# A change to a kernel

A Trainium2 kernel in Tile. Each change is traced through the code before it is run; then its result is given, and at the end why.

## The inputs

The reference program's inputs, by name, type and shape:

~~~text
x: float32 [4, 64, 64, 128]
L0_conv_cv1_w: float32 [64, 64]
L0_conv_cv1_g: float32 [64]
L0_conv_cv1_b: float32 [64]
L0_conv_in_proj_w: float32 [256, 64]
L0_conv_dw_w: float32 [3, 3, 1, 128]
L0_conv_dw_b: float32 [128]
L0_conv_x_proj_w: float32 [4, 36, 128]
L0_conv_dt_w: float32 [4, 128, 4]
L0_conv_dt_b: float32 [4, 128]
L0_conv_A_logs: float32 [512, 16]
L0_conv_Ds: float32 [512]
L0_conv_ln_g: float32 [128]
L0_conv_ln_b: float32 [128]
L0_conv_out_proj_w: float32 [64, 128]
L0_conv_cv2_w: float32 [64, 64]
L0_conv_cv2_g: float32 [64]
L0_conv_cv2_b: float32 [64]
L0_conv_bn0_g: float32 [64]
L0_conv_bn0_b: float32 [64]
L0_conv_c1_w: float32 [3, 3, 64, 64]
L0_conv_c1_b: float32 [64]
L0_conv_bn1_g: float32 [64]
L0_conv_bn1_b: float32 [64]
L0_conv_c2_w: float32 [3, 3, 64, 64]
L0_conv_c2_b: float32 [64]
L0_conv_bn2_g: float32 [64]
L0_conv_bn2_b: float32 [64]
L0_conv_c3_w: float32 [64, 64]
L0_conv_c3_b: float32 [64]
L0_conv_cv_w: float32 [64, 64]
L0_conv_cv_g: float32 [64]
L0_conv_cv_b: float32 [64]
L0_conv_cv3_w: float32 [128, 128]
L0_conv_cv3_g: float32 [128]
L0_conv_cv3_b: float32 [128]
L1_conv_ln1_w: float32 [128]
L1_conv_ln1_b: float32 [128]
L1_conv_in_proj_w: float32 [128, 512]
L1_conv_conv_w: float32 [256, 1, 3, 3]
L1_conv_conv_b: float32 [256]
L1_conv_x_proj_w: float32 [4, 40, 256]
L1_conv_dt_w: float32 [4, 256, 8]
L1_conv_dt_b: float32 [4, 256]
L1_conv_A_log: float32 [1024, 16]
L1_conv_Ds: float32 [1024]
L1_conv_onorm_w: float32 [256]
L1_conv_onorm_b: float32 [256]
L1_conv_out_proj_w: float32 [256, 128]
L1_conv_ln2_w: float32 [128]
L1_conv_ln2_b: float32 [128]
L1_conv_fc1_w: float32 [128, 512]
L1_conv_fc1_b: float32 [512]
L1_conv_fc2_w: float32 [512, 128]
L1_conv_fc2_b: float32 [128]
L2_conv_ln1_w: float32 [128]
L2_conv_ln1_b: float32 [128]
L2_conv_ln2_w: float32 [128]
L2_conv_ln2_b: float32 [128]
L2_conv_rel_pos: float32 [9, 8]
L2_conv_d_w1: float32 [392, 128]
L2_conv_d_b1: float32 [128]
L2_conv_d_w2: float32 [128, 1]
L2_conv_d_b2: float32 [1]
L2_conv_r_w1: float32 [392, 128]
L2_conv_r_b1: float32 [128]
L2_conv_r_w2: float32 [128, 1]
L2_conv_r_b2: float32 [1]
L2_conv_v_w: float32 [128, 128]
L2_conv_v_b: float32 [128]
L2_conv_o_w: float32 [128, 128]
L2_conv_o_b: float32 [128]
L2_conv_eml_gamma: float32 [1]
L2_conv_eml_lam: float32 [1]
L2_conv_eml_bias: float32 [1]
L3_conv_qkv_w: float32 [128, 384]
L3_conv_qkv_b: float32 [384]
L3_conv_proj_w: float32 [128, 128]
L3_conv_proj_b: float32 [128]
L3_conv_rpb: float32 [4, 13, 13]
L3_conv_g1_w: float32 [128, 64]
L3_conv_g1_b: float32 [64]
L3_conv_g2_w: float32 [64, 1]
L3_conv_g2_b: float32 [1]
~~~

## The kernel

This version passes the check below. Parts that the changes do not touch are left out, as marked.

~~~python
from contextlib import ExitStack
import numpy as np
import concourse.bass as bass
import concourse.tile as tile
from concourse import mybir
from concourse.masks import make_identity
F32 = mybir.dt.float32
BF16 = mybir.dt.bfloat16
AF = mybir.ActivationFunctionType
ALU = mybir.AluOpType
AX = mybir.AxisListType
PSUM = bass.MemoryType.PSUM
DRAM = bass.MemoryType.DRAM
P = 128
H = 64
HW = 64
L = HW * HW
T = 512
NCH = L // T
ROWS = T // HW
NS = 16
ND = 4
NG = 16
TS = 1024
HALVES = TS // T
NSTEP = L // TS
EPS = 1e-5
NEG = -1e30
RANKS = (4, 8)
TILES = (1, 2)
def image(t):
    return t.rearrange("p (r w) -> p r w", w=HW)
def chunk(c):
    return slice(c * T, (c + 1) * T)
class Consts:
    def __init__(self, tc, pool, d_gather, d_spread):
        nc = tc.nc
# ... lines 38 to 46 stand in the diff
        make_identity(nc, self.ident)
        self.ones128 = pool.tile([P, P], F32, name="ones128")
        nc.vector.memset(self.ones128, 1.0 / 128.0)
        self.cen128 = pool.tile([P, P], F32, name="cen128")
        nc.vector.tensor_sub(self.cen128, self.ident, self.ones128)
        self.cen256 = pool.tile([P, P], F32, name="cen256")
        self.neg256 = pool.tile([P, P], F32, name="neg256")
        nc.vector.memset(self.neg256, -1.0 / 256.0)
        nc.vector.tensor_add(self.cen256, self.ident, self.neg256)
        self.eps = pool.tile([P, 1], F32, name="eps")
        nc.vector.memset(self.eps, EPS)
class Counted:
    def __init__(self, engine, plan, kind):
        self.engine, self.plan, self.kind = engine, plan, kind
    def __getattr__(self, name):
        call = getattr(self.engine, name)
        kind = self.kind
        def counted(*args, **kw):
            out = kw.get("out", args[0] if args else None)
            if kind == "PE":
                lhs, rhs = args[1:3]
                us = (2.4e-3 if rhs.dtype == F32 else 1.0e-3) * columns(rhs) * columns(lhs) / P
            elif kind == "ACT":
# ... lines 70 to 77 left out
def columns(t):
    return int(np.prod(t.shape[1:]))
# ... lines 80 to 88 left out
        self.at = dict(PE=0.0, ACT=0.0, POOL=0.0)
# ... lines 90 to 99 left out
        self.at = dict(PE=0.0, ACT=0.0, POOL=0.0)
# ... lines 101 to 115 left out
        at = self.at
# ... lines 117 to 165 left out
class ScanWeights:
    def __init__(self, tc, C, pool, layer, d_xp, d_dtw, d_av):
        nc = tc.nc
        self.layer, self.nct, self.rank = layer, TILES[layer], RANKS[layer]
        nct, rank = self.nct, self.rank
        self.nc, self.pool, self.d_xp, self.d_dtw = nc, pool, d_xp, d_dtw
        n = ND * nct * NG
        av = pool.tile([P, n + 2 * ND * nct], F32, name=f"av{layer}")
        nc.sync.dma_start(out=av, in_=d_av)
        self.a = av[:, 0:n]
        nc.scalar.activation(self.a, self.a, AF.Exp)
        nc.vector.tensor_scalar_mul(self.a, self.a, -1.0)
        self.dtb = av[:, n : n + ND * nct].rearrange("p (k t) -> p k t", k=ND)
        ds = av[:, n + ND * nct :].rearrange("p (t k) -> p t k", t=nct)
        self.dsum = pool.tile([P, nct], F32, name=f"dsum{layer}")
        nc.vector.reduce_sum(self.dsum, ds, axis=AX.X)
        self.pick = pool.tile([P, P], F32, name=f"pick{layer}")
        one, two = (C.ident[:, i * H + rank + NS : i * H + rank + 2 * NS] for i in range(2))
        both = [P, NS, P // NS]
        nc.vector.tensor_add(
            self.pick.rearrange("p (n i) -> p n i", n=NS),
            one.unsqueeze(2).to_broadcast(both),
            two.unsqueeze(2).to_broadcast(both),
        )
    def load(self):
        nct, most = self.nct, max(TILES)
        tile = self.pool.tile([P, most * ND * (H + P)], F32, name="xpdt", tag="xpdt", bufs=1)
        self.xp = tile[:, 0 : nct * ND * H].rearrange("p (t k h) -> p t k h", t=nct, k=ND)
        at = most * ND * H
# ... lines 195 to 201 stand in the diff
        self.first = first
        self.x_done = False
        self.xc, self.xdd, self.prepared, self.states, self.y = [], {}, {}, {}, None
        self.steps = [
            (k, c) for k in range(ND) for c in (reversed(range(NSTEP)) if k >= 2 else range(NSTEP))
        ]
NU = ND * NSTEP * NG
AHEAD = 22
class Scans:
    def __init__(self, tc, C, pool, psum, dram, tasks, plan):
# ... lines 212 to 217 stand in the diff
    @staticmethod
    def view(t, k, c, part, parts):
        n = TS // parts
        at = c * TS + part * n
        if k % 2 == 0:
            return image(t[:, at : at + n])
# ... lines 224 to 229 stand in the diff
    def fetch(self, t):
        if t.first:
            t.xc = t.first.xc
            return
        self.plan.flush("side")
        t.xc = [self.pool.tile([P, L], F32, name=f"xc{i}", tag=f"xc{i}", bufs=1) for i in range(t.W.nct)]
        for c in range(NSTEP):
            for i, xc in enumerate(t.xc):
                cols = slice(c * TS, (c + 1) * TS)
                self.nc.sync.dma_start(out=xc[:, cols], in_=t.xcd[i][:, cols])
                yield
    def prepare(self, t, step):
        nc, W, half, post = self.plan, t.W, self.half, self.plan.post
        begin = self.plan.now
        k, c = t.steps[step]
        R = W.rank
        rows = R + 2 * NS
        if t.first is None:
            yield "PE" if W.nct > 1 else "PE ACT"
        xd = self.tile("xd", 2, shape=(P, T))
        if t.first is None:
            xdd = t.xdd[step] = self.dram.tile(
                [rows, TS], F32, name="xdd", tag=f"xdd{W.layer}", bufs=(4, 2 * len(t.steps))[W.layer]
            )
            ps = self.bank()
            for ti in range(W.nct):
                for i in range(HALVES):
                    nc.tensor.matmul(
                        image(ps[i * H : (i + 1) * H, :]),
                        W.xp[:, ti, k, :],
                        self.view(t.xc[ti], k, c, i, HALVES),
                        start=ti == 0,
                        stop=ti == W.nct - 1,
                    )
                if ti + 1 < W.nct:
                    yield "PE ACT" if ti + 2 == W.nct else "PE"
            nc.scalar.copy(xd, ps)
            def store_xd():
                for i in range(HALVES):
                    nc.sync.dma_start(out=xdd[:, half(i)], in_=xd[i * H : i * H + rows, :])
            post("prep", store_xd)
            ready = max(self.plan.done, self.plan.now) + LANDING
            yield "PE ACT"
        else:
            xdd, ready = t.first.xdd[step], begin
            for i in range(HALVES):
                nc.sync.dma_start(out=xd[i * H : i * H + rows, :], in_=xdd[:, half(i)])
            yield "PE ACT", self.plan.now + LANDING
        out = t.prepared[step] = {"xd": xd}
        def repeat():
            out["B"] = self.tile("repB", 2)
            src = bass.AP(xdd.tensor, xdd.offset + R * TS, [[TS, NS], [0, 8], [1, TS]])
            nc.sync.dma_start(out=out["B"], in_=src)
        post("rep", repeat, max(begin + 5 * UNIT, ready))
        bias = W.dtb[:, k, t.ct : t.ct + 1]
        delta, low = self.tile("delta", 1), self.tile("low", 1)
        for i in range(HALVES):
# ... lines 287 to 294 stand in the diff
            nc.scalar.activation(low[:, half(i)], ps, AF.Abs, bias=bias)
            nc.scalar.activation(delta[:, half(i)], ps, AF.Relu, bias=bias)
            yield "PE ACT" if i + 1 < HALVES else "ACT"
        nc.scalar.activation(low, low, AF.Exp, scale=-1.0)
        yield "ACT"
        nc.scalar.activation(low, low, AF.Ln, bias=1.0)
        yield "POOL"
        nc.gpsimd.tensor_add(delta, delta, low)
        yield "ACT POOL"
        parts = self.tile("parts", 1, shape=(P, 3, TS), dtype=BF16)
        nc.scalar.copy(parts[:, 0, :], delta)
        nc.gpsimd.tensor_mul(image(low), image(delta), self.view(t.xc[t.ct], k, c, 0, 1))
        yield "POOL"
        t.x_done = step == len(t.steps) - 1
        dud = out["du"] = self.dram.tile([P, TS], F32, name="dud", tag="dud", bufs=3)
        post("prep", lambda: nc.sync.dma_start(out=dud, in_=low))
        nc.gpsimd.tensor_sub(delta, delta, parts[:, 0, :])
        yield "ACT"
        nc.scalar.copy(parts[:, 1, :], delta)
        yield "POOL"
# ... lines 315 to 321 stand in the diff
        for i in range(12):
            j, part = divmod(i, 3)
            post("rep", lambda part=part, j=j: own(part, j), begin + (9 + 0.7 * i) * UNIT)
        yield ""
    def unit(self, u):
        n, i = divmod(u, NU)
        step, g = divmod(i, NG)
        i, jj, j = g // 8, g % 8 // 2, g % 2
        j += 2 * i
        t = self.tasks[n]
        return t, step, jj, j, 4 * j + jj
    def load(self, u):
        t, step, jj, j, g = self.unit(u)
        if g == 0:
            self.plan.flush("prep")
        dud = t.prepared[step]["du"]
        dub = self.live["dub", u] = self.tile("dub", 5)
        src = bass.AP(dud.tensor, dud.offset + 8 * g * TS, [[0, NS], [TS, 8], [1, TS]])
        self.nc.sync.dma_start(out=dub, in_=src)
    def times_b(self, u):
        t, step, jj, j, g = self.unit(u)
        if u % 2 == 0:
            self.live["h", u // 2] = self.tile("h", 3, shape=(P, 2, TS))
        dbu = self.live["h", u // 2][:, u % 2, :]
        self.nc.gpsimd.tensor_mul(dbu, self.live.pop(("dub", u)), t.prepared[step]["B"])
    def decay(self, u):
        t, step, jj, j, g = self.unit(u)
        dp = t.prepared[step]["delta"]
        da = self.live["da", u] = self.psum.tile([P, TS], F32, name="da", tag="da", bufs=2)
        for i in range(HALVES):
            cols = self.half(i)
            self.nc.tensor.matmul(da[:, cols], self.C.spread[:, jj, :], dp[:, j, cols], start=True, stop=True)
        at = (t.steps[step][0] * t.W.nct + t.ct) * NG + g
        self.nc.scalar.activation(da, da, AF.Exp, scale=t.W.a[:, at : at + 1])
    def scan(self, u):
        nc = self.nc
        t, step, jj, j, g = self.unit(u)
        way = slice(None, None, -1) if t.steps[step][0] >= 2 else slice(None)
        da, pair = self.live.pop(("da", u)), self.live["h", u // 2]
        h = pair[:, u % 2, :]
        nc.vector.tensor_tensor_scan(
            h[:, way],
            da[:, way],
            h[:, way],
            0.0 if step % NSTEP == 0 else t.states[step - 1][:, u % NG : u % NG + 1],
            ALU.mult,
            ALU.add,
        )
        if u % 2:
            hc = self.live["hc", u // 2] = self.tile("hc", 2, shape=(P, 2, TS))
            nc.vector.tensor_mul(hc, pair, t.prepared[step]["C"].unsqueeze(1).to_broadcast([P, 2, TS]))
    def save(self, p):
        t, step, jj, j, g = self.unit(2 * p)
        pair = self.live.pop(("h", p))
        i = 2 * p % NG
        if i == 0:
            t.states[step] = self.tile("state", 2, shape=(P, NG))
        if step % NSTEP < NSTEP - 1:
            end = 0 if t.steps[step][0] >= 2 else TS - 1
            self.nc.scalar.copy(t.states[step][:, i : i + 2], pair[:, :, end])
# ... lines 382 to 390 stand in the diff
    @staticmethod
    def part(t, k, c, b):
        y = t[:, b * L // 2 : (b + 1) * L // 2]
        if k % 2 == 0:
            return y[:, c * T : (c + 1) * T]
        n = TS // HW
        return y.rearrange("p (r w) -> p w r", w=HW)[:, c * n : (c + 1) * n, :]
    @staticmethod
    def like_part(ps, k):
        return ps if k % 2 == 0 else ps.rearrange("p (w r) -> p w r", r=HW // 2)
    def sum_so_far(self, u):
        t, step, jj, j, g = self.unit(u)
        k, c = t.steps[step]
        b = u % NG // 8
        yps = self.live["yps"] = self.psum.tile([P, T], F32, name="yps", tag="yps", bufs=1)
        if k == 0:
            if step == 0 and b == 0:
                t.skip = self.tile("skip", 1, shape=(P, P))
                self.nc.vector.tensor_scalar_mul(t.skip, self.C.ident, t.W.dsum[:, t.ct : t.ct + 1])
            for i in range(HALVES):
                self.nc.tensor.matmul(
                    image(yps[i * H : (i + 1) * H, :]),
                    t.skip[:, b * H : (b + 1) * H],
                    self.view(t.xc[t.ct], k, c, i, HALVES),
# ... lines 415 to 417 left out
        else:
            self.nc.tensor.matmul(
                self.like_part(yps, k), self.C.ident, self.part(t.y, k, c, b), start=True, stop=False
            )
    def add_up(self, p):
        hc = self.live.pop(("hc", p))
        for v in range(2):
            t, step, jj, j, g = self.unit(2 * p + v)
            for i in range(HALVES):
                at = i * H + 32 * v
# ... lines 428 to 430 left out
                else:
                    rhs = hc[:, v, :].rearrange("p (r i l) -> p r i l", i=HALVES, l=ROWS)[:, :, i, :]
                    out = out.rearrange("p (r l) -> p r l", l=ROWS)
                self.nc.tensor.matmul(out, self.C.gather[jj], rhs, start=False, stop=jj == 3)
    def keep(self, u):
        nc = self.nc
        t, step, jj, j, g = self.unit(u)
# ... lines 438 to 441 left out
        nc.scalar.copy(self.part(t.y, k, c, b), self.like_part(self.live.pop("yps"), k))
        if step < len(t.steps) - 1:
            return
        for i in range(HALVES):
            for v in range(2):
                at, to = i * H + 32 * v, b * H + 32 * v
# ... lines 448 to 450 left out
    def run(self, between):
        total = NU * len(self.tasks)
        first = self.tasks[0]
        first.W.load()
        for _ in self.fetch(first):
            pass
        for _ in self.prepare(first, 0):
# ... lines 458 to 460 left out
        for u in range(-7, total):
# ... lines 462 to 486 left out
            if rest == 0 and 0 < ahead < total // NG:
                n, step = divmod(ahead, NU // NG)
                if step == 0 and self.tasks[n].W is not self.tasks[n - 1].W:
                    self.tasks[n].W.load()
                if step == 0 and fetched < n:
                    fetch, fetched = self.fetch(self.tasks[n]), n
                    for _ in range(self.tasks[n].W.nct):
                        next(fetch, None)
                pieces = Lane(self.plan, "prep", self.prepare(self.tasks[n], step))
            n, step = divmod(ahead + 1, NU // NG)
            if step == 0 and fetched < n < len(self.tasks) and self.tasks[n - 1].x_done:
                fetch, fetched = self.fetch(self.tasks[n]), n
            next(fetch, None)
            while (pieces.count < rest - 4 or pieces.fits()) and pieces.step():
                pass
            if u >= 0:
                n, i = divmod(u, NU)
                if self.later:
                    self.later.pop(0)()
                between(n, i)
            if 0 <= u + 6 < total:
                self.load(u + 6)
        self.add_up(total // 2 - 1)
        self.save(total // 2 - 1)
        self.keep(total - 1)
        while self.later:
            self.later.pop(0)()
class Side:
    def __init__(self, tc, C, pool, psum, dram, x_in, d0, d1, plan):
        self.tc, self.nc, self.C = tc, plan, C
# ... lines 517 to 522 stand in the diff
            nc.vector.tensor_add(self.fold, self.fold, C.ident[:, 32 * i : 32 * i + 32])
        self.x0 = x_in
        nb = x_in.shape[0]
        self.x1 = dram.tile([nb, P, L], F32, name="x1")
        self.x2 = dram.tile([nb, P, L], F32, name="x2")
        self.d0a, self.d0b, d_v0 = d0
        self.v0 = self.tile("v0", tag="v0", shape=(P, d_v0.shape[1]))
        nc.sync.dma_start(out=self.v0, in_=d_v0)
        d_wa, d_wb, d_v1 = d1
        self.v1 = self.tile("v1", tag="v1", shape=(P, d_v1.shape[1]))
        nc.sync.dma_start(out=self.v1, in_=d_v1)
        v = self.v0
        self.cv12g, self.cv12b, self.bn0g, self.bn0b = (v[:, i : i + 1] for i in range(4))
        self.c3b, self.cvg, self.cvb, self.cv3g, self.cv3b, self.lng, self.lnb = (v[:, i : i + 1] for i in range(10, 17))
        self.dwb0, self.dww0 = v[:, 17:21], v[:, 21:33]
        self.cb = self.tile("cb", shape=(P, 2))
        self.bn12g = [v[:, i : i + 1] for i in (5, 8)]
        for i in range(2):
            bias, g, b = (v[:, 4 + 3 * i + j : 5 + 3 * i + j] for j in range(3))
            nc.vector.scalar_tensor_tensor(self.cb[:, i : i + 1], bias, g, b, ALU.mult, ALU.add)
        v = self.v1
        ln1w, ln1b, ln2w, ln2b, self.fc2b = (v[:, i : i + 1] for i in range(5))
        fc1b = v[:, 5:9]
# ... lines 546 to 548 left out
        self.bias1 = self.tile("bias1", tag="bias1", shape=(P, 8))
        self.w1a = dram.tile([P, 512], F32, name="w1a")
        self.w1b = dram.tile([P, 1280], F32, name="w1b")
        ps = self.bank()
# ... lines 553 to 558 left out
        ps = self.bank()
# ... lines 560 to 568 left out
        for b in range(nb):
            for layer in range(2):
                for ct in range(TILES[layer]):
                    key = layer, b, ct
                    self.xcd[key] = dram.tile([P, L], F32, name=f"xcd{layer}{b}{ct}")
                    self.yd[key] = dram.tile([P, L], F32, name=f"yd{layer}{b}{ct}")
                    self.xid[key] = dram.tile([P, L], F32, name=f"xid{layer}{b}{ct}")
                    self.szd[key] = dram.tile([P, L], F32, name=f"szd{layer}{b}{ct}")
            self.catd[b] = dram.tile([H, L], F32, name=f"catd{b}")
            self.ld[b] = [dram.tile([H, L], F32, name=f"ld{b}{i}") for i in range(2)]
    def tile(self, name, tag=None, shape=(P, T), bufs=1):
        tag = tag or name
        if tag == "o":
            self.turn += 1
            tag = self.output()
        if tag in self.storing:
            self.flush()
        return self.pool.tile(list(shape), F32, name=name, tag=tag, bufs=bufs)
# ... lines 587 to 602 left out
    def weights(self, src):
        self.flush()
        wt = self.tile("wts", shape=(P, 1280))[:, 0 : src.shape[1]]
        self.nc.sync.dma_start(out=wt, in_=src)
        return wt
    def act(self, out, in_, func, **kw):
        self.nc.scalar.activation(out, in_, func, **kw)
        if self.nc.running:
            self.nc.scalar.preload_act_table_set("natural_log_exp_and_others")
    def fetch(self, name, src):
        t = self.tile(name, bufs=2)
        self.nc.sync.dma_start(out=t, in_=src)
        self.landed = self.nc.now + LANDING
        return t
    @staticmethod
    def across(d, row, rows, c):
        return bass.AP(d.tensor, d.offset + row * L + c * T, [[T, P // rows], [L, rows], [1, T]])
    def tap(self, ps, lhs, pad, row, dx, **kw):
        out, at = slice(max(1 - dx, 0), min(HW + 1 - dx, HW)), slice(max(dx - 1, 0), min(HW - 1 + dx, HW))
        self.nc.tensor.matmul(image(ps)[:, :, out], lhs, pad[:, row : row + ROWS, at], **kw)
    def rows(self, pad, part, src, first, count):
        nc = self.nc
        a, b = max(first, 0), min(first + count, HW)
        if a > first:
            nc.gpsimd.memset(pad[part, 0 : a - first, :], 0.0)
# ... lines 628 to 637 stand in the diff
        return tiles, start
    def depthwise(self, w, bias, src, dst):
# ... lines 640 to 650 stand in the diff
            for dy in range(3):
                self.rows(pad, slice(dy * n, (dy + 1) * n), src[i * n : (i + 1) * n], half * HW // 2 + dy - 1, HW // 2)
        tiles, start = self.halves(load)
        for m in range(8):
            i, half = divmod(m, 2)
            pad, landed = tiles.pop()
            yield "PE", landed
            ps = self.bank()
# ... lines 659 to 665 stand in the diff
                    start(m + 1)
                yield "PE" if dx != 2 else self.when("TAB", "o")
            o = self.tile("o")
            self.act(o, ps, AF.Silu, bias=bias[:, i : i + 1])
            self.store("o", self.across(dst, i * n, n, 4 * half), o)
    def conv(self, w, src):
        lo, hi = slice(0, H), slice(H, P)
        yield "SP"
        self.flush()
        def load(pad, half):
            self.rows(pad, hi, src, half * HW // 2 - 1, HW // 2 + 2)
            self.rows(pad, lo, src, half * HW // 2, HW // 2)
        tiles, start = self.halves(load)
        for c in range(0, NCH, 2):
            if c % 4 == 0:
                pad, landed = tiles.pop()
                if c == 0:
                    start(1)
# ... lines 684 to 693 stand in the diff
        C, ps = self.C, self.bank()
        if len(xs) == 1:
            self.nc.tensor.matmul(ps, C.cen128, xs[0], start=True, stop=True)
        else:
            for n, x in enumerate(xs):
                self.nc.tensor.matmul(ps, C.cen256 if n == i else C.neg256, x, start=n == 0, stop=n == 1)
        return ps
    def norm(self, xs, out, then):
        nc, C = self.nc, self.C
        ds, sqs = [], []
        for i in range(len(xs)):
            ps = self.centered(xs, i)
            yield "ACT"
            d = self.tile(f"d{i}")
            nc.scalar.copy(d, ps)
            ds.append(d)
            if len(xs) == 1:
                sq = self.tile("sq")
                nc.scalar.activation(sq, ps, AF.Square)
                sqs.append(sq)
            yield "ACT" if i + 1 == len(xs) > 1 else "PE"
        if len(xs) > 1:
            for x, d in zip(xs, ds):
# ... lines 717 to 719 left out
        ps = self.bank()
# ... lines 721 to 726 left out
        nc.scalar.activation(rs, ps, AF.Ln, bias=C.eps, scale=1.0 / len(xs))
# ... lines 728 to 733 left out
    def pre0(self, b):
        self.before = True
        nc = self.nc
        wt = self.weights(self.d0a[:, 0 : 3 * P])
        cv12, inp = wt[:, 0:P], wt[0:H, P : 3 * P]
        lo, hi = slice(0, H), slice(H, P)
        x = self.fetch("x", self.x0[b, :, chunk(0)])
        for c in range(NCH):
# ... lines 742 to 751 left out
            nc.gpsimd.tensor_scalar(l[hi], rl[hi], self.bn0g[hi], self.bn0b[hi], ALU.mult, ALU.add)
# ... lines 753 to 758 left out
            self.store("sq", self.ld[b][0][:, chunk(c)], l[hi])
# ... lines 760 to 767 left out
    def convs(self, b):
        self.before = True
# ... lines 770 to 772 left out
        c3, cw = wt[:, 0:H], wt[:, H:].rearrange("p (n t c) -> p n t c", n=2, t=6)
        lo, hi = slice(0, H), slice(H, P)
        for i in range(2):
            for item in self.conv(cw[:, i], self.ld[b][i]):
# ... lines 777 to 783 left out
                if i == 0:
                    self.store(tag, self.across(self.ld[b][1], 0, H, c), l)
# ... lines 786 to 789 left out
                for half in (lo, hi):
# ... lines 791 to 794 left out
                self.store("o", self.across(self.catd[b], 0, H, c), o)
                yield "PE"
    def post0(self, b):
        self.before = False
        nc = self.nc
        lo, hi = slice(0, H), slice(H, P)
        wt = self.weights(self.d0b)
        cv, outp, cv3 = wt[lo, 0:H], wt[:, H : 2 * H], wt[:, P : 2 * P]
        y = self.fetch("x", self.yd[0, b, 0][:, chunk(0)])
        yield "PE", self.nc.now + FOUR_LANDING
        for c in range(NCH):
# ... lines 806 to 826 left out
            nc.tensor.matmul(ps[hi, :], cv, r[lo], start=True, stop=True)
            yield "TAB"
            self.act(cat[hi], ps[hi, :], AF.Silu, scale=self.cvg[hi], bias=self.cvb[hi])
# ... lines 830 to 839 left out
    def pre1(self, b):
        self.before = True
# ... lines 842 to 870 left out
        for ct in range(2):
            yield from self.depthwise(self.dww1[:, ct, :], self.dwb1[:, ct, :], self.xid[1, b, ct], self.xcd[1, b, ct])
    def post1(self, b, chunks=range(NCH), wt=None):
        self.before = False
# ... lines 875 to 878 left out
        def start(c):
            big = self.tile("big", shape=(P, 4, T))
            for ct in range(2):
                nc.sync.dma_start(out=big[:, ct, :], in_=self.yd[1, b, ct][:, chunk(c)])
            for ct in range(2):
                nc.sync.dma_start(out=big[:, 2 + ct, :], in_=self.szd[1, b, ct][:, chunk(c)])
            self.landed = nc.now + FOUR_LANDING
            return [big[:, i, :] for i in range(2)], [big[:, i, :] for i in range(2, 4)]
        ys, szs = start(chunks[0])
        yield "PE", self.landed
        for c in chunks:
# ... lines 890 to 892 left out
            for ct, n in enumerate(ns):
                nc.scalar.activation(n, n, AF.Identity, scale=self.onw[:, ct : ct + 1], bias=self.onb[:, ct : ct + 1])
                yield "POOL"
                nc.gpsimd.tensor_mul(n, n, szs[ct])
                yield "ACT" if ct == 0 else "PE"
            ps = self.bank()
            for ct, n in enumerate(ns):
                nc.tensor.matmul(ps, outp[:, ct, :], n, start=ct == 0, stop=ct == 1)
# ... lines 901 to 909 left out
            hid = self.tile("hid", "big", (P, 4, T))
# ... lines 911 to 930 left out
class Aside(Side):
    def __init__(self, side, n, spans, bank):
        self.__dict__.update(side.__dict__)
        self.storing, self.free = set(), {}
        parts = [span[:, i * T : (i + 1) * T] for span in spans for i in range(NCH)]
        big, parts = n * NCH // 2, parts[NCH:]
        self.big = spans[0][:, big * T : (big + 4) * T].rearrange("p (i t) -> p i t", i=4)
        self.parts, self.turn, self.own_bank = dict(), 0, bank
        names = ("d0", "d1", "sq", "x2", "o", "x", "x'")
        for i, name in enumerate(names):
            self.parts[name] = parts[n * len(names) + i]
    def tile(self, name, tag=None, shape=(P, T), bufs=1):
        tag = tag or name
        if tag == "big":
            return self.big
        if bufs == 2:
            self.turn += 1
            tag += "'" * (self.turn % 2)
        return self.parts[tag]
# ... lines 950 to 959 left out
    at = {which: n for n, which in enumerate(scans)}
    side = [(name, b, at.get(after, -1), at.get(before, len(scans))) for name, b, after, before in side]
    return scans, side
def scan_layers(tc, C, nb, x_in, d0, s0, d1, s1, out):
    nc = tc.nc
    with ExitStack() as es:
# ... lines 966 to 975 left out
        for n, (layer, b) in enumerate(groups):
            first = None
            for ct in range(TILES[layer]):
                xcd = [side.xcd[layer, b, i] for i in range(TILES[layer])]
                t = Task(Ws[layer], b, ct, first, xcd, side.yd[layer, b, ct])
# ... lines 981 to 1008 left out
        with tc.manual_schedule():
            for _ in side.pre0(0):
# ... lines 1011 to 1017 left out
            lanes = [side] + [
                Aside(side, n, spans, bank)
                for n, bank in enumerate(
                    lambda name=name, bufs=bufs: psum.tile([P, TS], F32, name=name, tag=name, bufs=bufs)[:, 0:T]
# ... lines 1022 to 1028 left out
PW = HW + 2
HR = HW // 2 + 2
class Edges:
    def __init__(self, tc, C, es, nb, x_in, x_out, d_w, d_rel, d_v):
        self.nc, self.C, self.x_in, self.x_out = tc.nc, C, x_in, x_out
        nc = self.nc
        wp = es.enter_context(tc.tile_pool(name="l2w", bufs=1))
# ... lines 1036 to 1038 left out
        w = wp.tile([P, d_w.shape[1]], F32, name="w")
# ... lines 1040 to 1044 left out
        v = wp.tile([P, d_v.shape[1]], F32, name="v")
# ... lines 1046 to 1069 left out
        ps = self.bank()
# ... lines 1071 to 1080 left out
        ps = self.bank()
# ... lines 1082 to 1084 left out
        fold = wp.tile([P, 32], F32, name="fold")
        nc.vector.tensor_copy(fold, C.ident[:, 0:32])
        for j in range(1, 4):
            nc.vector.tensor_add(fold, fold, C.ident[:, 32 * j : 32 * j + 32])
        row = wp.tile([P, 1], F32, name="row")
        nc.vector.reduce_sum(row, fold[:, 0:NB], axis=AX.X)
        self.mass = wp.tile([P, P], F32, name="mass")
        nc.vector.memset(self.mass, 0.0)
        for j in range(4):
            part = slice(32 * j, 32 * j + 32)
            nc.vector.tensor_copy(self.mass[part, part], row[part].to_broadcast([32, 32]))
# ... lines 1096 to 1108 left out
        for t in self.vals:
            nc.vector.tensor_copy(t.rearrange("p h w -> p (h w)"), vb.to_broadcast([P, HR * PW]))
# ... lines 1111 to 1114 left out
    def tile(self, name, bufs=1, shape=(P, T)):
        return self.pool.tile(list(shape), F32, name=name, tag=name, bufs=bufs)
    def statistics(self, b, c):
        nc, C, at = self.nc, self.C, {}
# ... lines 1119 to 1133 left out
        ps = self.bank()
        self.nc.tensor.matmul(ps, self.C.ones128, sq, start=True, stop=True)
        self.nc.scalar.copy(out, ps)
    def project(self, b, c):
# ... lines 1138 to 1142 left out
        def part(i):
            ps = self.bank()
            nc.tensor.matmul(ps, self.wnei[:, i, :], n, start=True, stop=True)
            self.rows(self.near[i][s], 1 + r * ROWS, image(ps), i)
            if c == 4:
                self.rows(self.near[i][0], HR - 1, image(ps)[:, 0:1, :], i)
        return [scale] + [lambda i=i: part(i) for i in range(2)]
    def rows(self, pad, first, some, i):
        to = pad[:, first : first + some.shape[1], 1 : 1 + HW]
        self.nc.scalar.activation(to, some, AF.Identity, bias=self.inb[:, i : i + 1])
    def values(self, b, s):
        def part(c, rows, first):
            ps = self.bank()
            n = self.norm[b % 2][:, c, rows.start * HW : rows.stop * HW]
            ps = ps[:, 0 : n.shape[1]]
            self.nc.tensor.matmul(ps, self.vw, n, start=True, stop=True)
            self.rows(self.vals[s], first, image(ps), 2)
        pieces = [lambda r=r: part(4 * s + r, slice(0, ROWS), 1 + r * ROWS) for r in range(4)]
        edge = (4, slice(0, 1), HR - 1) if s == 0 else (3, slice(ROWS - 1, ROWS), 0)
        return pieces + [lambda: part(*edge)]
# ... lines 1163 to 1165 left out
    def edges(self, b, s, side):
# ... lines 1167 to 1180 left out
        for n in range(steps):
# ... lines 1182 to 1190 left out
            dy, dx = divmod(t, 3)
            hids = []
            for pair in range(2):
                hid = self.tile("hid", 6, (P, 2, T))
                row = 2 * ROWS * pair + dy
                nc.vector.tensor_add(
                    hid.rearrange("p i (r w) -> p (i r) w", w=HW),
                    cen[pair].rearrange("p i (r w) -> p (i r) w", w=HW),
                    self.near[m][s][:, row : row + 2 * ROWS, dx : dx + HW],
# ... lines 1200 to 1255 left out
    def roots(self, logs):
        for rows in logs:
            self.nc.scalar.activation(rows, rows, AF.Ln, bias=self.C.eps)
        for rows in logs:
            self.nc.scalar.activation(rows, rows, AF.Exp, scale=-0.5)
    def gather(self, b, s, half, alone=False):
# ... lines 1262 to 1264 left out
        spread = {}
        def load(t):
            gd = half["gd"]
            spread[t] = self.tile("spread", 2, (P, 4, T))
            src = bass.AP(gd.tensor, gd.offset + t * T, [[0, P], [32 * T, 4], [1, T]])
            nc.sync.dma_start(out=spread[t], in_=src)
        def gate(t, pair):
            if pair == 0 and t + 1 < NB:
                load(t + 1)
            dy, dx = divmod(t, 3)
            js = slice(2 * pair, 2 * pair + 2)
            acc = half["acc"][:, js, :]
            part = acc if t == 0 else self.tile("part", 2, (P, 2, T))
            row = 2 * pair * ROWS + dy
            nc.vector.tensor_mul(
                part.rearrange("p i (r w) -> p (i r) w", w=HW),
                spread[t][:, js, :].rearrange("p i (r w) -> p (i r) w", w=HW),
                self.vals[s][:, row : row + 2 * ROWS, dx : dx + HW],
            )
            if t:
                (nc.vector if alone and pair else nc.gpsimd).tensor_add(acc, acc, part)
# ... lines 1286 to 1317 left out
def staggered(chunks):
    pieces = [chunk[0] for chunk in chunks[:1]]
    for i, (_, center, square, _) in enumerate(chunks):
# ... lines 1321 to 1328 left out
def merged(a, b):
    mixed = sorted([(i / len(a), 0, i) for i in range(len(a))] + [(i / len(b), 1, i) for i in range(len(b))])
    return [(a, b)[which][i] for _, which, i in mixed]
def layer2(tc, C, nb, x_in, x_out, d_w, d_rel, d_v, beside):
    with ExitStack() as es:
# ... lines 1334 to 1341 left out
        with tc.manual_schedule():
# ... lines 1343 to 1347 left out
            for b in range(nb):
                for s in range(2):
# ... lines 1350 to 1366 left out
                    if halves:
                        ahead = merged(E.gather(*halves[-1]), ahead)
# ... lines 1369 to 1373 left out
            run(E.gather(*last, alone=True))
# ... lines 1375 to 1382 left out
def first_key_row(t):
    return min(max(2 * t - 3, 0), HW - NKR)
def window_masks():
    m = np.full((P, len(CASES), NKR * HW), NEG, np.float32)
    for i, t in enumerate(CASES):
        for q in range(P):
            r, c = 2 * t + q // HW, q % HW
            r0 = min(max(r - KS // 2, 0), HW - KS) - first_key_row(t)
            c0 = min(max(c - KS // 2, 0), HW - KS)
            m[q, i].reshape(NKR, HW)[r0 : r0 + KS, c0 : c0 + KS] = 0.0
    return m
class Attention:
    NH, HD, LEAD = 4, 32, 2
    def __init__(self, tc, C, es, nb, x_in, y_out, d_w, d_v, d_b, lines, d_mask):
# ... lines 1397 to 1399 left out
        wp = es.enter_context(tc.tile_pool(name="l3w", bufs=1))
# ... lines 1401 to 1404 left out
        w = wp.tile([P, d_w.shape[1]], F32, name="w")
# ... lines 1406 to 1408 left out
        v = wp.tile([P, d_v.shape[1]], F32, name="v")
# ... lines 1410 to 1421 left out
        nc.vector.tensor_copy(vbs, vb.to_broadcast([P, P]))
        ps = self.bank()
# ... lines 1424 to 1426 left out
        self.bias = [wp.tile([P, self.NH, NKR * HW], F32, name=f"bias{i}") for i in range(len(CASES))]
    def bring_bias(self, i):
        nc, t = self.nc, CASES[i]
        mask = self.work.tile([P, NKR * HW], F32, name="mask", tag="mask", bufs=1)
        nc.sync.dma_start(out=mask, in_=self.d_mask[:, i, :])
        for h in range(self.NH):
            for r in range(2):
                dist = first_key_row(t) - (2 * t + r) + KS
                src = bass.AP(
                    self.lines.tensor,
                    self.lines.offset + (h * ND2 + dist) * HW * P + HW - 1,
                    [[P - 1, HW], [HW * P, NKR], [1, HW]],
                )
                nc.sync.dma_start(
                    out=self.bias[i][r * HW : (r + 1) * HW, h, :].rearrange("p (k w) -> p k w", w=HW),
# ... lines 1442 to 1457 left out
    def project(self, b, c):
# ... lines 1459 to 1484 left out
        def values(name, rows):
            ps = self.bank()
            for i, row in enumerate(rows):
                if row >= 0:
                    nc.tensor.matmul(
                        ps[:, i * P : (i + 1) * P], x[:, row * HW : row * HW + P], self.vw, start=True, stop=True
                    )
            v = im[name] = self.one.tile([P, 4, P], F32, name=name, tag=name)
            at = slice(sum(row < 0 for row in rows), 4)
# ... lines 1494 to 1505 left out
    def scores(self, n):
# ... lines 1507 to 1510 left out
        for h in range(self.NH):
            ch = slice(h * self.HD, (h + 1) * self.HD)
            self.nc.tensor.matmul(
                sps[:, h, :], q[ch], im["k"][ch, base * HW : (base + NKR) * HW], start=True, stop=True
# ... lines 1515 to 1547 left out
    def weigh(self, n):
# ... lines 1549 to 1551 left out
        for j in range(4):
            name, i = self.values(t, j)
            for h in range(self.NH):
                ch = slice(h * self.HD, (h + 1) * self.HD)
                self.nc.tensor.matmul(d[ch, 3, :], im[name][:, i, ch], st[:, h, j, :], start=j == 0, stop=j == 3)
    def one_over(self, n):
# ... lines 1558 to 1560 left out
        nc.gpsimd.tensor_copy(wide, total.unsqueeze(2).to_broadcast([P, self.NH, self.HD]))
# ... lines 1562 to 1583 left out
    def run(self):
# ... lines 1585 to 1598 left out
        for n in range(total + 4):
# ... lines 1600 to 1628 left out
            for _ in range(-(-len(pieces) // left)):
                pieces.pop(0)()
ND2 = 2 * KS + 1
def bias_lines(nc, pool, dram, d_rpb):
# ... lines 1633 to 1635 left out
        nc.sync.dma_start(out=line[h * ND2 + 1 : h * ND2 + 14, 57:70], in_=d_rpb[h])
    lines = dram.tile([4 * ND2, HW, P], F32, name="lines")
    def spread():
        nc.sync.dma_start(out=lines, in_=line.unsqueeze(1).to_broadcast([4 * ND2, HW, P]))
    return lines, spread
def layer3(tc, C, nb, x_in, y_out, *d):
    with ExitStack() as es:
        with tc.manual_schedule():
            Attention(tc, C, es, nb, x_in, y_out, *d).run()
def cols(*arrays):
    out = []
    for a in arrays:
        a = np.asarray(a)
        a = a.reshape(a.shape[0], -1)
        if a.shape[0] < P:
            a = np.concatenate([a, np.zeros((P - a.shape[0], a.shape[1]), a.dtype)])
        out.append(a)
    return np.ascontiguousarray(np.concatenate(out, 1))
def halves(a):
    a = np.asarray(a)
    return np.swapaxes(a.reshape(-1, P, *a.shape[1:]), 0, 1)
def scan_arrays(x_proj, dt_w, dt_b, a_log, d):
    nk, rows, di = x_proj.shape
# ... lines 1659 to 1665 stand in the diff
    gather = np.zeros((P, 4, 32), np.float32)
# ... lines 1667 to 1673 stand in the diff
    return np.tile(a.reshape(4, 32).T, (4, 1))
def folded_taps(a):
    return np.transpose(a.reshape(4, 32, 3, 3), (2, 1, 0, 3)).reshape(96, 12)
def pack1(p):
    return (
        cols(p["in_proj_w"]),
        cols(halves(p["out_proj_w"]), p["fc1_w"], halves(p["fc2_w"])),
        cols(
            p["ln1_w"], p["ln1_b"], p["ln2_w"], p["ln2_b"], p["fc2_b"],
            halves(p["fc1_b"]),
            halves(p["onorm_w"]), halves(p["onorm_b"]),
            *(folded_bias(a) for a in p["conv_b"].reshape(2, P)),
            *(folded_taps(a) for a in p["conv_w"].reshape(2, P, 9)),
        ),
    )
def pack0(p):
    def low(a):
        return np.concatenate([np.zeros_like(a), a])
    def shuffled(a):
        return np.swapaxes(a.reshape(2, 64, *a.shape[1:]), 0, 1).reshape(a.shape)
    cv12 = np.zeros((P, P), np.float32)
    cv12[H:, :H] = p["cv1_w"].T
    cv12[:H, H:] = p["cv2_w"].T
    def paired(a):
        w = np.transpose(a.reshape(3, 3, H, H), (0, 2, 1, 3))
        return np.concatenate([both(w[1], w[0]), low(w[2])], 1)
    def both(one, two):
        return np.concatenate([one, two])
# ... lines 1702 to 1714 left out
def pack2(p):
    def everywhere(a):
        return np.broadcast_to(a.reshape(1, 1), (P, 1))
    return dict(
# ... lines 1719 to 1721 left out
        rel=np.ascontiguousarray(
            np.concatenate([p["d_w1"][384:], p["r_w1"][384:], p["rel_pos"].T], 1)
# ... lines 1724 to 1730 left out
def pack3(p):
    return dict(
        w=cols(p["qkv_w"], p["proj_w"], p["g1_w"]),
        v=cols(
            p["qkv_b"][0:P], p["qkv_b"][P : 2 * P], np.broadcast_to(p["g2_b"].reshape(1, 1), (P, 1)),
            p["qkv_b"][2 * P :], p["g1_b"], p["g2_w"],
        ),
        b=np.ascontiguousarray(np.broadcast_to(p["proj_b"], (P, P))),
        rpb=p["rpb"],
        mask=window_masks(),
    )
def layers(tc, nb, x_in, y_out, units, d0, s0, d1, s1, d2, d3):
    with ExitStack() as es:
        const = es.enter_context(tc.tile_pool(name="const", bufs=1))
        dram = es.enter_context(tc.tile_pool(name="between", bufs=1, space=DRAM))
        C = Consts(tc, const, *units)
        d_w3, d_v3, d_b3, d_rpb, d_mask = d3
        lines, spread_lines = bias_lines(tc.nc, const, dram, d_rpb)
        x2 = dram.tile([nb, P, L], F32, name="x2")
        scan_layers(tc, C, nb, x_in, d0, s0, d1, s1, x2)
        x3 = dram.tile([nb, P, L], F32, name="x3")
        layer2(tc, C, nb, x2, x3, *d2, spread_lines)
        layer3(tc, C, nb, x3, y_out, d_w3, d_v3, d_b3, lines, d_mask)
def kernel(**inputs):
    import concourse.bacc as bacc
    from concourse.bass_utils import run_bass_kernel_spmd
# ... lines 1757 to 1763 stand in the diff
        arrays[name] = np.ascontiguousarray(a)
        return nc.dram_tensor(name, a.shape, mybir.dt.from_np(a.dtype), kind="ExternalInput").ap()
    def own(i):
        prefix = f"L{i}_conv_"
        return {n[len(prefix) :]: a for n, a in inputs.items() if n.startswith(prefix)}
    x_in = load("x", np.transpose(x.reshape(nb, L, P), (0, 2, 1)))
    p0, p1 = own(0), own(1)
    weights = [
        selectors(),
        pack0(p0),
        scan_arrays(p0["x_proj_w"], p0["dt_w"], p0["dt_b"], p0["A_logs"], p0["Ds"]),
        pack1(p1),
        scan_arrays(p1["x_proj_w"], p1["dt_w"], p1["dt_b"], p1["A_log"], p1["Ds"]),
        tuple(pack2(own(2)).values()),
        tuple(pack3(own(3)).values()),
    ]
    weights = [[load(f"w{i}_{j}", a) for j, a in enumerate(group)] for i, group in enumerate(weights)]
    y_out = nc.dram_tensor("out_dram", (nb, L, P), F32, kind="ExternalOutput").ap()
    with tile.TileContext(nc) as tc:
        layers(tc, nb, x_in, y_out, *weights)
    r = run_bass_kernel_spmd(nc, [arrays], core_ids=[0])
    return r.results[0]["out_dram"].reshape(x.shape)
~~~

## The check

Each version is built for the chip and then run in the instruction-level simulator with its race detector on. The run must end, and the outputs must be finite and agree with the reference within bounds. A version can fail by a data race, a semaphore race, a deadlock, NaN or inf, wrong values, a read of memory that it has not written, or a refusal by the build. The simulator fills memory that was never written with NaN and refuses most reads of bytes that still belong to an earlier tile. Tile gives a tile its slot at its first write; tiles of one tag take their slots in the order in which the code first writes them, while other ready work may be reordered; a deadlock over slots is found when the kernel is built. The race detector takes semaphore waits and drains, with what follows from them, as order. Queue order serves between TensorE's matmuls and transposes, except in the row-tile case below; on another engine it does not order a compute instruction's write after an earlier compute instruction's read, whatever the distance. It also counts as data races, when nothing orders them, two engines on one PSUM bank and 32-partition quadrant, reads included; two matmuls from different row tiles of one tiling mode into one bank and quadrant; and two Pool instructions in which different Q7 cores both read or both write the same 16 partitions, the cores being counted from each operand's start partition. A wait on an engine's compute instruction covers its earlier compute instructions. Most reads of SBUF or PSUM bytes last written under another tensor's name are refused, padding included.

## Change 1, to the kernel above

~~~diff
--- before.py
+++ after.py
@@ -38,9 +38,9 @@
         gather = pool.tile([P, 56], F32, name="gather")
         nc.sync.dma_start(out=gather, in_=d_gather)
         self.gather = [gather[:, 24 - 8 * jj : 56 - 8 * jj] for jj in range(4)]
-        self.spread = pool.tile([96, 4, P], BF16, name="spread")
+        self.spread = pool.tile([P, 4, P], BF16, name="spread")
         with tc.tile_pool(name="spread32", bufs=1) as tmp:
-            spread = tmp.tile([96, 4, P], F32, name="spread32")
+            spread = tmp.tile([P, 4, P], F32, name="spread32")
             nc.sync.dma_start(out=spread, in_=d_spread)
             nc.vector.tensor_copy(self.spread, spread)
         self.ident = pool.tile([P, P], F32, name="ident")
@@ -195,7 +195,7 @@
         self.dtw = tile[:, at : at + ND * nct * P].rearrange("p (k c) -> p k c", k=ND)
         self.nc.sync.dma_start(out=self.xp, in_=self.d_xp)
         for i in range(HALVES):
-            self.nc.sync.dma_start(out=self.dtw[i * H : i * H + self.rank], in_=self.d_dtw)
+            self.nc.sync.dma_start(out=self.dtw[i * H : (i + 1) * H], in_=self.d_dtw)
 class Task:
     def __init__(self, W, b, ct, first, xcd, yd):
         self.W, self.b, self.ct, self.xcd, self.yd = W, b, ct, xcd, yd
@@ -212,6 +212,8 @@
         self.tc, self.nc, self.C, self.plan = tc, tc.nc, C, plan
         self.pool, self.psum, self.dram, self.tasks = pool, psum, dram, tasks
         self.live, self.later = {}, []
+        for _ in range(2):
+            self.nc.vector.memset(self.parts()[96:P], 0.0)
     @staticmethod
     def half(i):
         return slice(i * T, (i + 1) * T)
@@ -224,6 +226,8 @@
         return t.rearrange("p (h w) -> p w h", w=HW)[:, at // HW : (at + n) // HW, :]
     def tile(self, name, bufs, tag=None, shape=(P, TS), dtype=F32):
         return self.pool.tile(list(shape), dtype, name=name, tag=tag or name, bufs=bufs)
+    def parts(self):
+        return self.tile("dp", 2, shape=(P, 4, TS), dtype=BF16)
     def bank(self):
         self.plan.holder = "prep"
         return self.psum.tile([P, T], F32, name="ms", tag="ms", bufs=1)
@@ -287,8 +291,8 @@
             ps = self.bank()
             nc.tensor.matmul(
                 ps,
-                W.dtw[i * H : i * H + R, k, t.ct * P : (t.ct + 1) * P],
-                xd[i * H : i * H + R, :],
+                W.dtw[i * H : (i + 1) * H, k, t.ct * P : (t.ct + 1) * P],
+                xd[i * H : (i + 1) * H, :],
                 start=True,
                 stop=True,
             )
@@ -315,7 +319,7 @@
         nc.gpsimd.tensor_sub(parts[:, 2, :], delta, parts[:, 1, :])
         def own(part, j):
             if j == part == 0:
-                out["delta"] = self.tile("dp", 2, shape=(96, 4, TS), dtype=BF16)
+                out["delta"] = self.parts()
             nc.sync.dma_start(
                 out=out["delta"][32 * part : 32 * part + 32, j, :], in_=parts[32 * j : 32 * j + 32, part, :]
             )
@@ -382,9 +386,8 @@
     def bring_c(self, u):
         t, step, jj, j, g = self.unit(u)
         c = t.prepared[step]["C"] = self.psum.tile([P, TS], F32, name="C", tag="C", bufs=1)
-        rows = t.W.rank + 2 * NS
         for i in range(HALVES):
-            at = slice(i * H, i * H + rows)
+            at = slice(i * H, (i + 1) * H)
             self.nc.tensor.matmul(
                 c[:, self.half(i)], t.W.pick[at, :], t.prepared[step]["xd"][at, :], start=True, stop=True
             )
@@ -517,6 +520,8 @@
         self.storing, self.free, self.turn, self.before = set(), {}, 0, True
         self.pool, self.psum, self.dram = pool, psum, dram
         nc = self.nc
+        for _ in range(2):
+            nc.vector.memset(self.pad(), 0.0)
         self.fold = self.tile("fold", shape=(P, 32))
         nc.vector.tensor_copy(self.fold, C.ident[:, 0:32])
         for i in range(1, 4):
@@ -628,10 +633,12 @@
         if b < first + count:
             nc.gpsimd.memset(pad[part, b - first : count, :], 0.0)
         nc.sync.dma_start(out=pad[part, a - first : b - first, :], in_=image(src)[:, a:b, :])
+    def pad(self):
+        return self.tile("pad", shape=(P, HW // 2 + 2, HW), bufs=2)
     def halves(self, load):
         tiles = []
         def start(n):
-            pad = self.tile("pad", shape=(P, HW // 2 + 2, HW), bufs=2)
+            pad = self.pad()
             load(pad, n)
             tiles.append((pad, self.nc.now + ROWS_LANDING))
         start(0)
@@ -640,11 +647,11 @@
         nc, n = self.nc, 32
         yield "SP POOL"
         self.flush()
-        diag = self.tile("diag", "big", (3 * n, 12, n))
+        diag = self.tile("diag", "big", (P, 12, n))
         nc.gpsimd.tensor_mul(
             diag,
-            self.fold[0 : 3 * n].unsqueeze(1).to_broadcast([3 * n, 12, n]),
-            w[0 : 3 * n].unsqueeze(2).to_broadcast([3 * n, 12, n]),
+            self.fold.unsqueeze(1).to_broadcast([P, 12, n]),
+            w.unsqueeze(2).to_broadcast([P, 12, n]),
         )
         def load(pad, m):
             i, half = divmod(m, 2)
@@ -659,7 +666,7 @@
             for dx in (1, 0, 2):
                 for j in range(4):
                     self.tap(
-                        ps[j * n : (j + 1) * n, :], diag[:, 3 * i + dx, :], pad[0 : 3 * n], j * ROWS,
+                        ps[j * n : (j + 1) * n, :], diag[:, 3 * i + dx, :], pad, j * ROWS,
                         dx, start=dx == 1, stop=dx == 2,
                     )
                 if dx == 1 and m + 1 < 8:
@@ -684,10 +691,9 @@
             yield "PE", landed
             ps = self.bank()
             for t, (dy, dx) in enumerate(((0, 1), (0, 0), (0, 2), (2, 0), (2, 1), (2, 2))):
-                part = hi if dy else slice(0, P)
                 for j, half in enumerate((lo, hi)):
                     row = (c % 4 + j) * ROWS + dy
-                    self.tap(ps[half, :], w[part, dx + 3 * (dy > 0), :], pad[part], row, dx, start=t == 0, stop=t == 5)
+                    self.tap(ps[half, :], w[:, dx + 3 * (dy > 0), :], pad, row, dx, start=t == 0, stop=t == 5)
                 yield "PE" if t < 5 else self.when("ACT", f"d{c // 2 % 2}")
             yield c, ps
     def centered(self, xs, i):
@@ -1659,7 +1665,7 @@
     a = np.transpose(a_log.reshape(nk, di // 8, 8, NS), (3, 2, 0, 1)).reshape(P, nk * di // 8)
     return (
         np.ascontiguousarray(halves(np.transpose(np.pad(x_proj, ((0, 0), (0, H - rows), (0, 0))), (2, 0, 1)))),
-        np.ascontiguousarray(np.transpose(dt_w, (2, 0, 1))),
+        np.ascontiguousarray(np.pad(np.transpose(dt_w, (2, 0, 1)), ((0, H - dt_w.shape[2]), (0, 0), (0, 0)))),
         cols(a, np.swapaxes(halves(dt_b.T), 1, 2), halves(d.reshape(nk, di).T)),
     )
 def selectors():
@@ -1667,7 +1673,8 @@
     for p in range(P):
         for jj in range(4):
             gather[p, jj, 8 * jj + p % 8] = 1.0
-    spread = np.tile(np.transpose(gather, (2, 1, 0)), (3, 1, 1))
+    spread = np.tile(np.transpose(gather, (2, 1, 0)), (4, 1, 1))
+    spread[96:] = 0.0
     gather = np.concatenate([gather[:, 3, :], np.zeros((P, 24), np.float32)], 1)
     return gather, np.ascontiguousarray(spread)
 def folded_bias(a):
@@ -1757,7 +1764,7 @@
     inputs = {name: np.asarray(a) for name, a in inputs.items()}
     x = inputs["x"]
     nb = x.shape[0]
-    nc = bacc.Bacc("TRN2", target_bir_lowering=False, num_devices=1)
+    nc = bacc.Bacc("TRN2", target_bir_lowering=False, num_devices=1, dynamic_dma_scratch_size=1024)
     arrays = {}
     def load(name, a):
         name = f"in_{name}_dram"
~~~

### Trace

1. Hunks in order.
- `Consts`: `self.spread` and `spread32` grow from 96 to 128 partitions.
- `ScanWeights.load`: the `dtw` DMA fills `H` = 64 rows per half instead of `rank` rows (tag `xpdt`).
- `Scans.__init__`: two new tiles of tag `dp`, each memset on partitions 96:128 only.
- `Scans.parts`: new helper, tag `dp`, bufs 2, shape (128, 4, 1024) bf16.
- `prepare`: the dt matmul reads 64 rows of `dtw` and `xd` instead of `R`.
- `own`: `out["delta"]` comes from `self.parts()`.
- `bring_c`: reads 64 rows of `pick` and `xd` instead of `rows`.
- `Side.__init__`: two new tiles of tag `pad`, memset whole.
- `Side.pad`, `halves`: helper for the same tag, bufs 2, shape unchanged.
- `depthwise`: `diag` on 128 partitions; the taps read all of `pad`.
- `conv`: all taps read 128 partitions of `w` and `pad`.
- `scan_arrays`: `dt_w` zero-padded to 64 rows.
- `selectors`: `spread` tiled four times, rows 96: zeroed.
- `kernel`: `dynamic_dma_scratch_size=1024`.

2. `spread`. The host array is `np.transpose(gather, (2, 1, 0))`, shape (32, 4, 128), tiled to (128, 4, 128). The DMA and the `tensor_copy` cover all 128 partitions of tiles of the same shape. Bytes per partition do not change, and the matmul in `decay` gets 128 rows on both operands.

3. `dtw`. `np.transpose(dt_w, (2, 0, 1))` is (rank, 4, di); the pad adds `H - dt_w.shape[2]` rows, where `dt_w.shape[2]` is the rank, giving (64, 4, di). The two DMAs write partitions 0:64 and 64:128 of `self.dtw`. Every row that the dt matmul reads from `dtw` is written by `load`.

4. `pad` in `Side.__init__`. Two tiles take the two slots and are memset; nothing reads them, so they are released after the memset and no slot cycle arises from them. Each later `self.pad()` is a new tile. The zeros were written to the earlier tiles.

5. `pad` in `depthwise`. `halves` calls `start(0)`, which makes a new tile and runs `load`: `self.rows(pad, slice(dy * n, (dy + 1) * n), ...)` for dy = 0, 1, 2 with n = 32. That writes partitions 0:32, 32:64, 64:96, rows 0:32. For m = 0 (i = 0, half = 0): dy = 0 has first = -1, so row 0 is memset and rows 1:32 come by DMA; dy = 1 and 2 fill rows 0:32 by DMA. For m = 7 (half = 1): dy = 2 has first = 33, b = 64, rows 0:31 by DMA and row 31 by memset. No trip touches partitions 96:128. The tap now reads `pad[:, row : row + ROWS, at]` on all 128 partitions; the first is dx = 1, j = 0, rows 0:8. Who wrote partitions 96:128 of this tile? Nobody. Those bytes were last written by the memset tile or by a `conv` tile in the same slot, and the check refuses most reads of bytes that still belong to an earlier tile. The zero weights in `diag` do not matter, since the read itself is refused.

6. `diag`. `self.fold` is (128, 32) and fully written. `w` is a slice of `v0` or of `v1` (the `dww1` line is left out), both loaded whole; `cols` pads the 96 rows of `folded_taps` with zeros. All three operands start at partition 0, so the Pool cores stay on their own partitions. Size is 12·32·4 = 1536 bytes against 8192 for tag `big`. Nothing is wrong here.

7. `pad` in `conv`. `hi` gets count 34 rows (0:34); `lo` gets count 32 rows (0:32). With dy = 2 the row is `(c % 4 + j) * 8 + 2`. For c = 0: rows 2:10 and 10:18, inside `lo`'s written range. For c = 2: j = 0 gives 18:26, j = 1 gives 26:34. Rows 32 and 33 of partitions 0:64 are never written in this tile; the removed `part = hi if dy` kept them out. At c = 2 and c = 6 the matmul reads foreign bytes again. The weights `low(w[2])` are zero there and are loaded, which would make the value harmless but not the read.

8. `dp`. `own(part, j)` writes `out["delta"][32 * part : 32 * part + 32, j, :]` with `j, part = divmod(i, 3)`, so part is 0, 1, 2 and partitions 0:96 are written, for j = 0..3. `decay` reads `dp[:, j, cols]`, now 128 partitions. For u = 0 (step 0, g = 0, j = 0) the tile is the third of tag `dp`, in a slot whose partitions 96:128 were written by a memset tile of `Scans.__init__`. Each later step makes a further tile with the same gap. This read of an earlier tile's bytes occurs on the very first `decay`.

9. `xd` with `t.first is None`. The matmuls write `ps[i * H : (i + 1) * H]` with `xp` padded to 64 columns, and `nc.scalar.copy(xd, ps)` writes all 128 partitions. The wider reads in the dt matmul and `bring_c` are covered. `pick` is written on all 128 partitions and its rows outside `rank + NS : rank + 2 * NS` of each half are zero.

10. `xd` with `t.first` set (layer 1, ct = 1). The DMA writes `xd[i * H : i * H + rows, :]`, rows = 8 + 32 = 40, so partitions 0:40 and 64:104. The dt matmul now reads 0:64 and 64:128, and `bring_c` too. Partitions 40:64 and 104:128 still hold an earlier `xd` tile's data. A fourth read of the same class, late in the run.

11. PSUM and row tiles. The dt matmul for i = 0 and i = 1 uses row positions 0 and 64, as before, with tile height now 64 instead of 32; each goes into a new `ms` tile, and the second waits for the slot released after the ScalarE reads. `bring_c` writes `c[:, half(i)]`, banks apart for the two row tiles. The taps now all start at row 0 with 128 rows, one row tile, which queue order serves. No bank conflict is added.

12. Space. The allocator reserves bytes on all partitions, so the 96 to 128 growth adds none per partition; `dp` stays 4·1024·2 = 8192 bytes per slot and `pad` 34·64·4 = 8704. The smaller DMA scratch can only free room. The printed DMAs are all `nc.sync.dma_start`; the Trainium skill ("SBUF — State Buffer") ties the scratch to the descriptor rings of GpSimd-issued DMAs. Whether the builder accepts the value 1024, the Trainium skill does not say. The memset on `[96:P]` starts at a quadrant boundary and covers 32 partitions of SBUF on VectorE, a legal operand.

13. Weighing. Steps 5, 7, 8 and 10 each show a matmul reading bytes that its tile never wrote, on every schedule. `side.pre0(0)` runs before the scans; the lines where it may call `depthwise` are left out, so the first fault is either the `pad` read of step 5 or the `dp` read of step 8, both of one class. The memsets put finite zeros in the slots, so NaN would not come first. A refusal of the new keyword is possible but unsupported by the printed lines. The forecast is a refused read of bytes belonging to an earlier tile.

Verdict before the run: it reads memory that it has not written, or goes out of bounds (chance of passing: 7 in 100).

### Result

The version read memory that it had not written, or went out of bounds.

~~~text
RuntimeError: Attempt to read data for sbuf tensor pad_383 (id: 75) accessed memory that's potentially conflicting with
  - pad_120 (line 591, 
~~~

## Trying a fix

Step 5 found it, or step 7 for a `conv` tile: `pad_383` (id 75) reads bytes belonging to `pad_120`, created at line 591. Steps 8 and 10 name the same slip. Rotating two zeroed tiles, and storing all `H` rows of `xd`, keeps the wide reads.

~~~diff
--- before.py
+++ after.py
@@ -213,6 +213,7 @@
         self.pool, self.psum, self.dram, self.tasks = pool, psum, dram, tasks
         self.live, self.later = {}, []
-        for _ in range(2):
-            self.nc.vector.memset(self.parts()[96:P], 0.0)
+        self.split = [self.tile("dp", 2, shape=(P, 4, TS), dtype=BF16) for _ in range(2)]
+        for t in self.split:
+            self.nc.vector.memset(t[96:P], 0.0)
     @staticmethod
     def half(i):
@@ -228,5 +229,6 @@
         return self.pool.tile(list(shape), dtype, name=name, tag=tag or name, bufs=bufs)
     def parts(self):
-        return self.tile("dp", 2, shape=(P, 4, TS), dtype=BF16)
+        self.split.reverse()
+        return self.split[0]
     def bank(self):
         self.plan.holder = "prep"
@@ -248,5 +250,5 @@
         k, c = t.steps[step]
         R = W.rank
-        rows = R + 2 * NS
+        rows = H
         if t.first is None:
             yield "PE" if W.nct > 1 else "PE ACT"
@@ -521,6 +523,7 @@
         self.pool, self.psum, self.dram = pool, psum, dram
         nc = self.nc
-        for _ in range(2):
-            nc.vector.memset(self.pad(), 0.0)
+        self.pads = [self.tile("pad", shape=(P, HW // 2 + 2, HW), bufs=2) for _ in range(2)]
+        for pad in self.pads:
+            nc.vector.memset(pad, 0.0)
         self.fold = self.tile("fold", shape=(P, 32))
         nc.vector.tensor_copy(self.fold, C.ident[:, 0:32])
@@ -635,5 +638,6 @@
         nc.sync.dma_start(out=pad[part, a - first : b - first, :], in_=image(src)[:, a:b, :])
     def pad(self):
-        return self.tile("pad", shape=(P, HW // 2 + 2, HW), bufs=2)
+        self.pads.reverse()
+        return self.pads[0]
     def halves(self, load):
         tiles = []
~~~

Each wide read now meets bytes of its own tensor: zeros from the memset, or finite `conv` data under zero weights. `xd` arrives with 64 rows per half. SBUF totals stay the same; only `xdd` in DRAM grows. The risks are a left-out user of tag `pad` or `dp`, which would deadlock over slots, and a `dp` refill issued before the last `decay` reading it. The printed pacing speaks against the latter. Chance of passing: 80 in 100.

The patched version passed the check.

The run confirms, though not on a chip, that the five edits together pass. It does not separate step 5 from step 7, nor prove the `dp` and `rows = H` hunks, which no run tested alone. That a `dp` tile is refilled only after its last `decay` was not settled by the printed pacing: the calls of `decay` in `run` and the plan that paces the posts are left out. The passed run and its value check support it. The patch cures the ownership fault and keeps every wide read. Given up are the release of the `pad` and `dp` slots after each use, now held until the last use, and a compact `xdd`: 64 rows for 36 or 40. No further place shows.

## Why change 1 failed

The rule comes from the check: most reads of bytes that still belong to an earlier tile are refused, whatever their value. Before the change `pad[0 : 3 * n]`, `part = hi if dy`, the 96-partition `dp` and the reads cut to `R` or `rows` kept such bytes out.

Likely only the checker objects: the foreign bytes in `pad` are memset zeros or finite `conv` rows meeting zero weights, provided both slots were zeroed (not run on a chip).

The trace in hindsight. Steps 5 and 7 foretold the failure. The message names `pad`, which settles step 13's doubt between `pad` and `dp`; it does not separate step 5 from step 7. The run got past the build, so `dynamic_dma_scratch_size=1024` was accepted, closing step 12's doubt. The gaps of steps 7, 8 and 10 are gone in the patched version too, but no run failed on step 8's or step 10's. Step 4's "Two tiles take the two slots" was a guess. Step 6's zero padding is printed for `pack1` only, and step 13's order rested on left-out lines of `pre0`.

To carry over. When a change widens a read, even over zero-weighted padding, check that the very tile being read had those partitions and rows written. A memset on an earlier tile of the same tag does not count for later tiles in that slot.
